# A change to a kernel

A Trainium2 kernel in raw Bass. Each change is traced through the code before it is run; then its result is given, and at the end why.

## The inputs

The reference program's inputs, by name, type and shape:

~~~text
x: float32 [6250, 256]
src: int32 [100000]
dst: int32 [100000]
edge_attr_64: float32 [100000, 64]
L0_gnn_W1: float32 [64, 256]
L0_gnn_b1: float32 [256]
L0_gnn_W2: float32 [256, 256]
L0_gnn_b2: float32 [256]
L0_gnn_U1: float32 [512, 256]
L0_gnn_c1: float32 [256]
L0_gnn_U2: float32 [256, 256]
L0_gnn_c2: float32 [256]
L0_ffn_gate_w: float32 [256, 8]
L0_ffn_gate_b: float32 [8]
L0_ffn_W1: float32 [8, 256, 512]
L0_ffn_b1: float32 [8, 512]
L0_ffn_W2: float32 [8, 512, 256]
L0_ffn_b2: float32 [8, 256]
~~~

## The kernel

This version passes the check below. Parts that the changes do not touch are left out, as marked.

~~~python
import concourse.bass as bass
import numpy as np
from concourse import mybir
from contextlib import ExitStack
F32 = mybir.dt.float32
F32R = mybir.dt.float32r
F16 = mybir.dt.float16
I32 = mybir.dt.int32
ALU = mybir.AluOpType
ACT = mybir.ActivationFunctionType
AX = mybir.AxisListType
P = 128
N_NODES = 6250
N_EDGES = 100000
D = 256
DC = D // P
NRBF = 64
NT = -(-N_NODES // P)
NPAD = NT * P
SUP = 512
ST = SUP // P
NS = -(-N_EDGES // SUP)
EPAD = NS * SUP
HALF_S = NS // 2
WIN = 64
PACK = 1 << 13
AW = NPAD + WIN
GT = 7
NG = NT // GT
GN = GT * P
GH = GN // 2
NE = 8
H = 512
HC = H // P
XB = 512
XT = XB // P
# ... lines 37 to 43 stand in the diff
MSG_SCALE = 2 * H_SCALE
class Alloc:
    def __init__(self, nc, ctx, stage):
        self.nc, self.ctx, self.stage = nc, ctx, stage
    def sb(self, name, shape, dt=F32):
        return self.ctx.enter_context(self.nc.sbuf_tensor(f"{self.stage}_{name}", shape, dt))
    def ps(self, name, shape):
        return self.ctx.enter_context(self.nc.psum_tensor(f"{self.stage}_{name}", shape, F32))
    def sem(self, name):
        return self.ctx.enter_context(self.nc.semaphore(f"{self.stage}_{name}"))
def inverse_root(dve, chain, r, root, v):
    chain(dve.reciprocal(r, root))
    chain(dve.tensor_tensor(root, r, r, ALU.mult))
    chain(dve.tensor_tensor(root, root, v, ALU.mult))
    chain(dve.tensor_scalar(root, root, -0.5, 1.5, ALU.mult, ALU.add))
    chain(dve.tensor_tensor(r, r, root, ALU.mult))
def normalise(nc, x, scaled_h, dst_rows, seg_scratch, seg_table):
    with ExitStack() as ctx:
        a = Alloc(nc, ctx, "norm")
        xin = [a.sb(f"x{i}", [P, GT, D]) for i in range(2)]
# ... lines 64 to 69 left out
        rows = a.sb("dst_rows", [HALF_S, 2, SUP], I32)
        rows_f = a.sb("dst_rows_f", [HALF_S, 2, SUP])
        span = a.sb("span", [HALF_S, 2, 2])
        span_i = a.sb("span_i", [HALF_S, 2, 2], I32)
        flat = a.sb("flat", [1, NS, 2], I32)
        flat_f = a.sb("flat_f", [1, NS])
        zeros = a.sb("zeros", [1, NS])
        upto = a.sb("upto", [1, NS])
        table = a.sb("table", [1, NS, 4], I32)
# ... lines 79 to 81 left out
        rows_in = a.sem("rows_in")
# ... lines 83 to 87 left out
        step = a.sem("vector_step")
# ... lines 89 to 94 left out
        def _(sp):
            sp.dma_start(rows[:], dst_rows).then_inc(rows_in, 16)
            for g in range(NG):
# ... lines 98 to 101 left out
        def _(act):
# ... lines 103 to 106 left out
            for g in range(NG):
# ... lines 108 to 111 left out
                if g == 1:
                    act.wait_ge(table_ready, 1)
                    act.dma_start(seg_table, table[:]).then_inc(table_out, 16)
            act.wait_ge(table_out, 16)
            act.wait_ge(h_out[0], 16 * ((NG + 1) // 2))
            act.wait_ge(h_out[1], 16 * (NG // 2))
        @block.vector
        def _(dve):
            n = [0]
            def link(ins):
                n[0] += 1
                ins.then_inc(step, 1)
                dve.wait_ge(step, n[0])
            def spans():
                dve.wait_ge(rows_in, 16)
# ... lines 127 to 133 left out
            def window_table():
# ... lines 135 to 144 left out
                nc.vector.tensor_copy(table[:, :, 2], upto[:]).then_inc(table_ready, 1)
            spans()
            for g in range(NG):
# ... lines 148 to 156 left out
                nc.vector.tensor_scalar(var[:], mv[:, :, 1], EPS, H_SCALE ** -2, ALU.add, ALU.mult).then_inc(var_ready, 1)
# ... lines 158 to 168 left out
def entry(eng, table, row, column):
    most = (PACK * (NPAD // WIN + 1), NPAD - 1, NS * (NPAD // WIN))[column]
    return eng.value_load(table[0:1, bass.ds(row, 1), column:column + 1].rearrange("o s c -> o (s c)"),
                          min_val=0, max_val=most)
def edges(nc, aggr, rbf, src_cols, dst_cols, scaled_h, seg_table, w1, b1, w2, b2):
    with ExitStack() as ctx:
        a = Alloc(nc, ctx, "edge")
        w1f = a.sb("w1f", [P, D])
        w1hi, w1lo = a.sb("w1hi", [P, D], F32R), a.sb("w1lo", [P, D], F32R)
        w2f = a.sb("w2f", [P, DC, D])
        w2hi, w2lo = a.sb("w2hi", [P, DC, D], F32R), a.sb("w2lo", [P, DC, D], F32R)
        b1c = a.sb("b1c", [P, DC])
# ... lines 181 to 188 left out
        node = a.sb("node", [P, AW])
        table = a.sb("table", [1, NS, 4], I32)
# ... lines 191 to 202 left out
        p1 = a.ps("p1", [P, DC, SUP])
        p2 = [a.ps(f"p2_{i}", [P, ST, D]) for i in range(2)]
        pg = [a.ps(f"pg{i}", [P, DC, 256]) for i in range(2)]
        consts_in = a.sem("consts_in")
# ... lines 207 to 211 left out
        l1_done = a.sem("l1_done")
# ... lines 213 to 215 left out
        l2_done = a.sem("l2_done")
        tanh_done = a.sem("tanh_done")
        rows_in = [a.sem(f"rows_in{i}") for i in range(4)]
# ... lines 219 to 229 left out
        xhi_done = a.sem("xhi_done")
# ... lines 231 to 234 left out
        def _(sp):
            sp.dma_start(src[:], src_cols).then_inc(src_in, 16)
            sp.dma_start(w1f[0:NRBF, :], w1).then_inc(consts_in, 16)
            sp.dma_start(w1f[NRBF:P, :], w1).then_inc(consts_in, 16)
            sp.dma_start(w2f[:], w2.rearrange("(c p) n -> p c n", p=P)).then_inc(consts_in, 16)
            sp.dma_start(b1c[:], b1).then_inc(consts_in, 16)
            sp.dma_start(b2f[0:1, :], b2).then_inc(consts_in, 16)
            sp.dma_start(b2f[32:33, :], b2).then_inc(consts_in, 16)
            sp.dma_start(dst[:], dst_cols).then_inc(consts_in, 16)
            sp.dma_start(table[:], seg_table).then_inc(consts_in, 16)
            sp.dma_start(starts[:], seg_table[0].partition_broadcast(P)).then_inc(consts_in, 16)
            def load(q, u, first):
                if not first:
                    sp.wait_ge(x_split, 2 * q - 2)
                cols = bass.ds(q * (2 * SUP), 2 * SUP)
                sp.dma_start(xr[u][0:NRBF, :], rbf[:, cols]).then_inc(x_in[u], 16)
                sp.dma_start(xr[u][NRBF:P, :], rbf[:, cols]).then_inc(x_in[u], 16)
# ... lines 252 to 257 left out
        def _(pool):
# ... lines 259 to 263 left out
            def gather(k, u, first):
                if not first:
                    pool.wait_ge(msg_done, k - 3)
                nc.gpsimd.tensor_copy(idx[u][:], src[:, bass.ds(k * ST, ST)]).then_inc(idx_copied, 1)
                pool.wait_ge(idx_copied, k + 1)
                pool.sem_inc(idx_seen, 1)
                for t in range(ST):
# ... lines 271 to 273 left out
                    ).then_inc(rows_in[u], 16)
# ... lines 275 to 280 left out
        def _(act):
            act.wait_ge(consts_in, 16 * NCONST)
            def silu(k, u, first):
                act.wait_ge(l1_done, k + 1)
# ... lines 285 to 289 left out
            def round_hi(k, u, first):
                act.wait_ge(silu_done, k + 1)
                if not first:
                    act.wait_ge(l2_done, k - 1)
                nc.scalar.activation(hhi[u][:], hid[u][:], ACT.Copy).then_inc(hi_done, 1)
            def tanh(k, u, first):
                act.wait_ge(l2_done, k + 1)
                if not first:
                    act.wait_ge(mlo_done, k - 1)
                nc.scalar.activation(msg[u][:], p2[u][:], ACT.Tanh, scale=0.5).then_inc(tanh_done, 1)
            def round_msg(k, u, first):
# ... lines 301 to 303 left out
                nc.scalar.activation(mhi[u][:], msg[u % 2][:], ACT.Copy).then_inc(mhi_done, 1)
            def round_x(k, u, first, loaded):
                act.wait_ge(x_in[(u // 2) % 2], loaded)
                if not first:
                    act.wait_ge(l1_done, k - 1)
                part = xr[(u // 2) % 2][:, (u % 2) * SUP:(u % 2 + 1) * SUP]
                nc.scalar.activation(xs[u % 2][:], part, ACT.Copy).then_inc(xhi_done, 1)
            def step(k, u, start, loaded):
# ... lines 312 to 331 left out
        def _(dve):
            n = [0]
            def chain(ins):
                n[0] += 1
                ins.then_inc(prep, 1)
                dve.wait_ge(prep, n[0])
            dve.wait_ge(consts_in, 16 * NCONST)
# ... lines 339 to 353 left out
            def split_x(k, u):
                dve.wait_ge(xhi_done, k + 1)
                part = xr[(u // 2) % 2][:, (u % 2) * SUP:(u % 2 + 1) * SUP]
                nc.vector.tensor_tensor(xs[u % 2][NRBF:P, :], part[NRBF:P, :], xs[u % 2][NRBF:P, :].bitcast(F32),
                                        ALU.subtract).then_inc(x_split, 1)
            def lo(k, u, first):
                dve.wait_ge(hi_done, k + 1)
                if not first:
                    dve.wait_ge(l2_done, k - 1)
                nc.vector.tensor_tensor(hlo[u % 2][:], hid[u % 2][:], hhi[u % 2][:].bitcast(F32),
                                        ALU.subtract).then_inc(lo_done, 1)
            def message(k, u, filled):
                dve.wait_ge(tanh_done, k + 1)
                dve.wait_ge(rows_in[u], filled)
                nc.vector.scalar_tensor_tensor(out=msg[u % 2][:], in0=msg[u % 2][:], scalar=1.0,
                                               in1=ghs[u][:].rearrange("p t d -> p (t d)"),
                                               op0=ALU.add, op1=ALU.mult).then_inc(msg_done, 1)
            def low_msg(k, u, first):
# ... lines 372 to 374 left out
                nc.vector.tensor_tensor(mlo[u][:], msg[u % 2][:], mhi[u][:], ALU.subtract).then_inc(mlo_done, 1)
# ... lines 376 to 383 left out
            def add(k, u, first, word):
                w0 = nc.s_assert_within(word - word // PACK * PACK, 0, NPAD - 1,
                                        skip_runtime_bounds_check_because="it is a node")
# ... lines 387 to 389 left out
                part = aggr[:, :, bass.ds(w0, WIN)]
                nc.vector.tensor_tensor(part, part, pg[u % 2][:, :, 0:WIN], ALU.add).then_inc(sum_added, 1)
                extra(k, u, word)
            def extra(k, u, word):
                with dve.If(word >= PACK):
                    w0 = entry(dve, table, k, 1)
                    before = entry(dve, table, k, 2)
                    with dve.Fori(0, word // PACK) as j:
                        dve.wait_ge(sum_added, k + 1)
                        offset = nc.s_assert_within(
                            j * WIN + WIN, 0, NPAD - 1,
                            skip_runtime_bounds_check_because="it is at most the span of the nodes")
                        start = nc.s_assert_within(
                            w0 + j * WIN + WIN, 0, NPAD - 1,
                            skip_runtime_bounds_check_because="it is at most the superblock's last node")
                        compare(ohx[:], k, offset).then_inc(extra_onehot, 1)
                        dve.wait_ge(extra_sum, before + j + 1)
                        part = aggr[:, :, bass.ds(start, WIN)]
                        nc.vector.tensor_tensor(part, part, pg[u % 2][:, :, 0:WIN], ALU.add)\
                            .then_inc(extra_added, 1)
                        dve.wait_ge(extra_added, before + j + 1)
            def step(k, u, start, filled, ahead=True):
# ... lines 412 to 418 left out
                if start >= 4:
                    word = entry(dve, table, k - 4, 0)
# ... lines 421 to 444 left out
        def _(pe):
            pe.wait_ge(weights_split, 1)
            pe.wait_ge(consts_in, 16 * NCONST)
            mm = nc.tensor.matmul
            def layer1(k, u, first):
# ... lines 450 to 456 left out
                last.then_inc(l1_done, 1)
            def layer2(k, u, first):
# ... lines 459 to 461 left out
                for t in range(ST):
                    out = p2[u % 2][:, t, :]
                    mm(out, one[:], b2parts[:], start=True, stop=False)
                    for c in range(DC):
                        hi = hhi[u % 2][:, c, t * P:(t + 1) * P]
                        lo = hlo[u % 2][:, c, t * P:(t + 1) * P]
# ... lines 468 to 470 left out
                last.then_inc(l2_done, 1)
            def segment(k, u, one_hot):
                for c in range(DC):
                    for t in range(ST):
                        part = slice(t * D + c * P, t * D + (c + 1) * P)
# ... lines 476 to 485 left out
            def extra(k, u, word):
                with pe.If(word >= PACK):
                    before = entry(pe, table, k, 2)
                    with pe.Fori(0, word // PACK) as j:
                        pe.wait_ge(extra_onehot, before + j + 1)
                        segment(k, u, ohx).then_inc(extra_sum, 1)
                    pe.wait_ge(extra_added, before + word // PACK)
            def step(k, u, start):
# ... lines 494 to 496 left out
                if start >= 4:
                    word = entry(pe, table, k - 4, 0)
# ... lines 499 to 512 left out
def nodes(nc, aggr, route, x, scaled_h, x1_rows, lists, results, u1, c1, u2, c2, gate_w, gate_b):
    slot_a, slot_b, weight_a, weight_b, fill, _, _ = route
    with ExitStack() as ctx:
        a = Alloc(nc, ctx, "node")
        BF = mybir.dt.bfloat16
        zeros = a.sb("zeros", [P, 1, D])
# ... lines 519 to 524 left out
        ident = a.sb("ident", [P, P])
# ... lines 526 to 555 left out
        pt = a.ps("pt", [P, 2, 512])
# ... lines 557 to 562 left out
        consts_in = a.sem("consts_in")
# ... lines 564 to 568 left out
        turned = a.sem("turned")
# ... lines 570 to 594 left out
        def rows(ap, g):
            return ap[bass.ds(g * GN, GN), :].rearrange("(t p) d -> p t d", p=P)
        @block.sync
        def _(sp):
            sp.dma_start(u1f[:], u1.rearrange("(c p) n -> p c n", p=P)).then_inc(consts_in, 16)
            sp.dma_start(u2f[:], u2.rearrange("(c p) n -> p c n", p=P)).then_inc(consts_in, 16)
            sp.dma_start(gw[:], gate_w.rearrange("(c p) n -> p c n", p=P)).then_inc(consts_in, 16)
            sp.dma_start(c1c[:], c1).then_inc(consts_in, 16)
            sp.dma_start(c2r[:], c2.partition_broadcast(P)).then_inc(consts_in, 16)
            sp.dma_start(gb[:], gate_b.partition_broadcast(P)).then_inc(consts_in, 16)
            def load(g, u, early):
                if not early:
                    sp.wait_ge(x1_done, g - 1)
                sp.dma_start(xg[u][:], rows(x, g)).then_inc(x_in[u], 16)
                sp.dma_start(hg[u][:], rows(scaled_h, g)).then_inc(x_in[u], 16)
            def clear(g):
                out = results[bass.ds(g * (CLEAR * P), CLEAR * P), :].rearrange("(t p) d -> p t d", p=P)
                sp.dma_start(out, zeros[:].broadcast_to([P, CLEAR, D])).then_inc(cleared, 16)
            def store(g, u):
                clear(g)
                sp.wait_ge(x1_done, g + 1)
                sp.dma_start(rows(x1_rows, g), x1[u][:]).then_inc(x1_out[u], 16)
# ... lines 617 to 627 left out
            sp.wait_ge(cleared, 16 * NG)
            sp.wait_ge(x1_out[0], 16 * ((NG + 1) // 2))
            sp.wait_ge(x1_out[1], 16 * (NG // 2))
        @block.gpsimd
        def _(pool):
            nc.gpsimd.memset(ident[:], 0.0).then_inc(mask_zero, 1)
# ... lines 634 to 636 left out
            nc.gpsimd.memset(zeros[:], 0.0).then_inc(masks, 1)
# ... lines 638 to 644 left out
            def scatter(g, u):
                pool.wait_ge(slots_done, g + 1)
                pool.sem_inc(slots_seen, 1)
# ... lines 648 to 656 left out
            pool.wait_ge(f_sent[0], 16 * 2 * GT * ((NG + 1) // 2))
            pool.wait_ge(f_sent[1], 16 * 2 * GT * (NG // 2))
# ... lines 659 to 665 left out
        def _(act):
            act.wait_ge(consts_in, 16 * NCONST)
            def copy(n, out):
                act.wait_ge(turned, n + 1)
# ... lines 670 to 678 left out
            def step(k, u):
# ... lines 680 to 704 left out
        def _(pe):
            mm = nc.tensor.matmul
            pe.wait_ge(consts_in, 16 * NCONST)
            pe.wait_ge(masks, 5)
            pe.wait_ge(prep, 1)
            def turn(n, tiles, c):
# ... lines 711 to 715 left out
                last.then_inc(turned, 1)
# ... lines 717 to 754 left out
            def step(k, u, next_loaded):
# ... lines 756 to 799 left out
        def _(dve):
            dve.wait_ge(consts_in, 16 * NCONST)
            nc.vector.tensor_scalar(u1f[:, 0:DC, :], u1f[:, 0:DC, :], 1 / H_SCALE, None, ALU.mult)
            nc.vector.tensor_scalar(u1f[:, DC:, :], u1f[:, DC:, :], 1 / MSG_SCALE, None, ALU.mult).then_inc(prep, 1)
# ... lines 804 to 808 left out
            def linker(sem, g, per_group):
                n = [0]
                def link(ins):
                    n[0] += 1
                    assert n[0] <= per_group
                    ins.then_inc(sem, 1)
                    dve.wait_ge(sem, g * per_group + n[0])
                return link
            def base(g, u, loaded):
                link = linker(base_links, g, 2)
                dve.wait_ge(x_in[u], loaded)
                if not isinstance(g, int) or g >= 2:
                    dve.wait_ge(x1_out[u], (g // 2) * 16 if isinstance(g, int) else (loaded - 32) // 2)
                    dve.wait_ge(f_sent[u], (g // 2) * (32 * GT) if isinstance(g, int) else (loaded - 32) * GT)
# ... lines 823 to 832 left out
            def norm(g, u):
# ... lines 834 to 838 left out
                dve.sem_inc(stats_seen, 1)
# ... lines 840 to 855 left out
            def shift(g):
# ... lines 857 to 861 left out
                nc.vector.tensor_tensor(logit[:], logit[:], top[:].unsqueeze(2).broadcast_to([P, GT, NE]),
                                        ALU.subtract).then_inc(shift_done, 1)
            def router(g):
# ... lines 865 to 871 left out
                other = prob[:].unsqueeze(2).broadcast_to(wide)
                own = prob[:].unsqueeze(3).broadcast_to(wide)
                nc.vector.tensor_tensor(beats[:], other, own, ALU.is_gt)
                link(nc.vector.tensor_tensor(ties[:], other, own, ALU.is_equal))
                link(nc.vector.tensor_tensor(ties[:], ties[:], lower[:].unsqueeze(1).broadcast_to(wide), ALU.mult))
                link(nc.vector.tensor_tensor(beats[:], beats[:], ties[:], ALU.add))
                link(nc.vector.tensor_reduce(rank[:], beats[:], AX.X, ALU.add))
# ... lines 879 to 881 left out
                tiles = bass.ds(g * GT, GT)
                link(nc.vector.tensor_tensor(pick[:], first[:], prob[:], ALU.mult))
                nc.vector.tensor_reduce(weight_a[:, tiles], pick[:], AX.X, ALU.add)
                link(nc.vector.tensor_tensor(rank[:], second[:], prob[:], ALU.mult))
                nc.vector.tensor_reduce(weight_b[:, tiles], rank[:], AX.X, ALU.add)
            def route(g, u):
                link = linker(route_links, g, 3)
                dve.wait_ge(place_done, g + 1)
                link(nc.vector.tensor_tensor(place[:], pplace.rearrange("p (t e) -> p t e", e=NE),
                                             fill[:].unsqueeze(1).broadcast_to([P, GT, NE]), ALU.add))
                nc.vector.tensor_tensor(fill[:], fill[:], ptotal, ALU.add)
                nc.vector.tensor_tensor(first[:], first[:], place[:], ALU.mult)
                link(nc.vector.tensor_tensor(second[:], second[:], place[:], ALU.mult))
                nc.vector.tensor_reduce(slot_f[:, 0, :], first[:], AX.X, ALU.add)
                link(nc.vector.tensor_reduce(slot_f[:, 1, :], second[:], AX.X, ALU.add))
                tiles = bass.ds(g * GT, GT)
                nc.vector.tensor_copy(slot_a[:, tiles], slot_f[:, 0, :])
                nc.vector.tensor_copy(slot_b[:, tiles], slot_f[:, 1, :])
# ... lines 900 to 902 left out
            def step(k, u, next_loaded):
                fixed = isinstance(k, int)
                if not fixed or k >= 1:
                    shift(k - 1)
                if not fixed or k < NG:
                    update(k, u)
                if not fixed or k >= 1:
                    router(k - 1)
                if not fixed or k < NG:
                    norm(k, u)
                if not fixed or k >= 1:
                    route(k - 1, 1 - u)
                if not fixed or k < NG - 1:
                    base(k + 1, 1 - u, next_loaded)
            base(0, 0, 32)
            step(0, 0, 32)
            step(1, 1, 64)
            with dve.Fori(1, LOOPS) as i:
                for u in range(2):
                    step(i * 2 + u, u, i * 32 + (32 if u == 0 else 64))
            for k in range(NG - 1, NG + 1):
                step(k, k % 2, None)
def experts(nc, route, lists, results, w1, b1, w2, b2):
    slot_a, slot_b, _, _, fill, index_a, index_b = route
    with ExitStack() as ctx:
        a = Alloc(nc, ctx, "exp")
        count = a.sb("count", [P, NE])
# ... lines 930 to 964 stand in the diff
        xhi_done = a.sem("xhi_done")
        xlo_done = a.sem("xlo_done")
        l1_done = a.sem("l1_done")
        gelu_done = a.sem("gelu_done")
# ... lines 969 to 1019 stand in the diff
            nc.gpsimd.memset(ident[:], 0.0).then_inc(ident_done, 1)
# ... lines 1021 to 1058 stand in the diff
            def chain(ins):
                n[0] += 1
                ins.then_inc(prep, 1)
                dve.wait_ge(prep, n[0])
# ... lines 1063 to 1142 stand in the diff
                        mm(p1[:, j, :], hi, xhi[:, c, :], start=c == 0, stop=False)
                        mm(p1[:, j, :], hi, xlo[:, c, :], start=False, stop=False)
# ... lines 1145 to 1165 stand in the diff
        a = Alloc(nc, ctx, "comb")
        x1 = [a.sb(f"x1_{i}", [P, GT, D]) for i in range(2)]
        ya = [a.sb(f"ya{i}", [P, GT, D]) for i in range(2)]
        yb = [a.sb(f"yb{i}", [P, GT, D]) for i in range(2)]
        x1_in = [a.sem(f"x1_in{i}") for i in range(2)]
        y_in = [a.sem(f"y_in{i}") for i in range(2)]
        half_done = a.sem("half_done")
        sum_done = a.sem("sum_done")
        sent = [a.sem(f"sent{i}") for i in range(2)]
        block = ctx.enter_context(nc.Block())
        x_v = x1_rows.rearrange("(g t p) d -> g p t d", p=P, t=GT)
        o_v = out.rearrange("(g t p) d -> g p t d", p=P, t=GT)
        @block.sync
        def _(sp):
            for g in range(NG):
                if g >= 2:
                    sp.wait_ge(sent[g % 2], 16 * (g // 2))
                sp.dma_start(x1[g % 2][:], x_v[g]).then_inc(x1_in[g % 2], 16)
        @block.gpsimd
        def _(pool):
            for g in range(NG):
                if g >= 2:
                    pool.wait_ge(sum_done, g - 1)
                for t in range(GT):
                    for slot, y in ((index_a, ya), (index_b, yb)):
                        nc.gpsimd.indirect_dma_start(
                            out=y[g % 2][:, t, :], out_offset=None, in_=results,
                            in_offset=bass.IndirectOffsetOnAxis(ap=slot[:, g * GT + t:g * GT + t + 1], axis=0),
                        ).then_inc(y_in[g % 2], 16)
        @block.vector
        def _(dve):
            for g in range(NG):
                dve.wait_ge(x1_in[g % 2], 16 * (g // 2 + 1))
                dve.wait_ge(y_in[g % 2], 16 * 2 * GT * (g // 2 + 1))
                for step, (weight, y) in enumerate(((weight_a, ya), (weight_b, yb))):
                    for t in range(GT):
                        tile = g * GT + t
                        last = nc.vector.scalar_tensor_tensor(
                            out=x1[g % 2][:, t, :], in0=y[g % 2][:, t, :], scalar=weight[:, tile:tile + 1],
                            in1=x1[g % 2][:, t, :], op0=ALU.mult, op1=ALU.add)
                    if step == 0:
# ... lines 1207 to 1210 left out
        def _(act):
            for g in range(NG):
                act.wait_ge(sum_done, g + 1)
                act.dma_start(o_v[g], x1[g % 2][:]).then_inc(sent[g % 2], 16)
            act.wait_ge(sent[0], 16 * ((NG + 1) // 2))
            act.wait_ge(sent[1], 16 * (NG // 2))
def build(nc, x, src_cols, dst_cols, dst_rows, rbf, w1, b1, w2, b2, u1, c1, u2, c2,
          gate_w, gate_b, ew1, eb1, ew2, eb2, out):
    scaled_h = nc.dram_tensor("scaled_h", (NPAD, D), F32, kind="Internal").ap()
    seg_scratch = nc.dram_tensor("seg_scratch", (NS, 2), I32, kind="Internal").ap()
    seg_table = nc.dram_tensor("seg_table", (1, NS, 4), I32, kind="Internal").ap()
    x1_rows = nc.dram_tensor("x1_rows", (NPAD, D), F32, kind="Internal").ap()
    lists = nc.dram_tensor("lists", (NE * LIST, D), F32, kind="Internal").ap()
    results = nc.dram_tensor("results", (RES, D), F32, kind="Internal").ap()
    with ExitStack() as ctx:
        a = Alloc(nc, ctx, "all")
        route = (a.sb("slot_a", [P, NT]), a.sb("slot_b", [P, NT]),
                 a.sb("weight_a", [P, NT]), a.sb("weight_b", [P, NT]), a.sb("fill", [P, NE]),
                 a.sb("index_a", [P, NT], I32), a.sb("index_b", [P, NT], I32))
        with ExitStack() as inner:
            aggr = inner.enter_context(nc.sbuf_tensor("aggr", [P, DC, AW], F32))
            normalise(nc, x, scaled_h, dst_rows, seg_scratch, seg_table)
            edges(nc, aggr, rbf, src_cols, dst_cols, scaled_h, seg_table, w1, b1, w2, b2)
            nodes(nc, aggr, route, x, scaled_h, x1_rows, lists, results, u1, c1, u2, c2, gate_w, gate_b)
        experts(nc, route, lists, results, ew1, eb1, ew2, eb2)
        combine(nc, route, x1_rows, results, out)
def kernel(**inputs):
# ... lines 1238 to 1240 left out
    def padded(a, rows, value=0):
        return np.concatenate([a, np.full((rows - a.shape[0], *a.shape[1:]), value, a.dtype)])
    src = padded(v["src"], EPAD)
    dst = padded(v["dst"], EPAD, NPAD - 1)
    arrays = {
        "x": padded(v["x"], NPAD),
        "src_cols": src.reshape(NS * ST, P).T,
        "dst_cols": dst.reshape(NS * ST, P).T,
        "dst_rows": dst.reshape(2, HALF_S, SUP).transpose(1, 0, 2),
        "rbf": padded(v["edge_attr_64"], EPAD).T,
        "w1": v["L0_gnn_W1"],
        "b1": v["L0_gnn_b1"].reshape(DC, P).T,
        "w2": v["L0_gnn_W2"],
        "b2": v["L0_gnn_b2"].reshape(1, D),
        "u1": v["L0_gnn_U1"],
        "c1": v["L0_gnn_c1"].reshape(DC, P).T,
        "u2": v["L0_gnn_U2"],
        "c2": v["L0_gnn_c2"],
        "gate_w": v["L0_ffn_gate_w"],
        "gate_b": v["L0_ffn_gate_b"],
# ... lines 1261 to 1267 stand in the diff
    for name, a in arrays.items():
        feeds[f"in_{name}"] = np.ascontiguousarray(a)
        args.append(nc.dram_tensor(f"in_{name}", a.shape, mybir.dt.from_np(a.dtype), kind="ExternalInput").ap())
    out = nc.dram_tensor("out", (NPAD, D), F32, kind="ExternalOutput").ap()
    build(nc, *args, out)
    result = run_bass_kernel_spmd(nc, [feeds], core_ids=[0])
    return result.results[0]["out"][:N_NODES]
~~~

## The check

Each version is built for the chip and then run in the instruction-level simulator with its race detector on. The run must end, and the outputs must be finite and agree with the reference within bounds. A version can fail by a data race, a semaphore race, a deadlock, NaN or inf, wrong values, a read of memory that it has not written, or a refusal by the build. The simulator fills memory that was never written with NaN and refuses most reads of bytes that still belong to an earlier tile. The race detector takes semaphore waits and drains, with what follows from them, as order. Queue order serves between TensorE's matmuls and transposes, except in the row-tile case below; on another engine it does not order a compute instruction's write after an earlier compute instruction's read, whatever the distance. It also counts as data races, when nothing orders them, two engines on one PSUM bank and 32-partition quadrant, reads included; two matmuls from different row tiles of one tiling mode into one bank and quadrant; and two Pool instructions in which different Q7 cores both read or both write the same 16 partitions, the cores being counted from each operand's start partition. A wait on an engine's compute instruction covers its earlier compute instructions. Most reads of SBUF or PSUM bytes last written under another tensor's name are refused, padding included.

## Change 1, to the kernel above

~~~diff
--- before.py
+++ after.py
@@ -37,7 +37,9 @@
 LIST = NPAD + XB
 MOST = -(-NPAD // XB)
 ALL = 2 * NPAD // XB + NE
-CLEAR = -(-ALL * XB // (NG * P))
+LISTED = 1 << MOST.bit_length()
+WHY = "ALL blocks hold two rows per node however they are routed"
+CLEAR = -(-(ALL + 1) * XB // (NG * P))
 RES = CLEAR * NG * P
 EPS = 1e-5
 H_SCALE = 512.0
@@ -930,35 +932,41 @@
         count_i = a.sb("count_i", [P, NE], I32)
         blocks_i = a.sb("blocks_i", [P, NE], I32)
         blocks_f = a.sb("blocks_f", [P, NE])
+        packed = a.sb("packed", [P, NE])
         upto = a.sb("upto", [P, NE])
         nought = a.sb("nought", [P, NE])
         shift = a.sb("shift", [P, NE])
-        moved = [a.sb(f"moved{i}", [P, NT]) for i in range(2)]
-        table = a.sb("table", [P, NE, 4], I32)
+        moved = [[a.sb(f"moved{c}{i}", [P, NT]) for i in range(2)] for c in "ab"]
+        table = a.sb("table", [P, NE, 2], I32)
         zeros = a.sb("zeros", [P, XT, D])
         ident = a.sb("ident", [P, P])
-        w1f = a.sb("w1f", [P, DC, H])
-        w2f = a.sb("w2f", [P, HC, D])
+        w1f = [a.sb(f"w1f{i}", [P, DC, H]) for i in range(2)]
+        w2f = [a.sb(f"w2f{i}", [P, HC, D]) for i in range(2)]
         w1hi = [a.sb(f"w1hi{i}", [P, DC, H], F32R) for i in range(2)]
         w1lo = [a.sb(f"w1lo{i}", [P, DC, H], F32R) for i in range(2)]
         w2hi = [a.sb(f"w2hi{i}", [P, HC, D], F32R) for i in range(2)]
         w2lo = [a.sb(f"w2lo{i}", [P, HC, D], F32R) for i in range(2)]
         b1c = a.sb("b1c", [P, NE, HC])
-        b2r = a.sb("b2r", [P, NE, D])
+        b2c = a.sb("b2c", [P, NE, DC])
         rows = a.sb("rows", [P, XT, D])
         xhi, xlo = a.sb("xhi", [P, DC, XB], F32R), a.sb("xlo", [P, DC, XB], F32R)
         g = a.sb("g", [P, HC, XB])
         ghi, glo = a.sb("ghi", [P, HC, XB], F32R), a.sb("glo", [P, HC, XB], F32R)
+        yt = a.sb("yt", [P, DC, XB])
         y = a.sb("y", [P, XT, D])
-        pt = a.ps("pt", [P, DC, XB])
+        px = a.ps("px", [P, 2, 512])
+        pt = px[:].rearrange("p b n -> p (b n)").rearrange("p (c n) -> p c n", c=DC)
+        py = px[:].rearrange("p b n -> p (b n)").rearrange("p (t d) -> p t d", d=D)
         p1 = a.ps("p1", [P, HC, XB])
-        p2 = a.ps("p2", [P, XT, D])
+        p2 = a.ps("p2", [P, DC, XB])
         consts_in = a.sem("consts_in")
         zero_done = a.sem("zero_done")
         ident_done = a.sem("ident_done")
         table_done = a.sem("table_done")
-        tails_out = a.sem("tails_out")
-        w_in = a.sem("w_in")
+        upto_done = a.sem("upto_done")
+        tails_out = [a.sem(f"tails_out{i}") for i in range(2)]
+        tails_seen = a.sem("tails_seen")
+        w_in = [a.sem(f"w_in{i}") for i in range(2)]
         w_split = a.sem("w_split")
         rows_in = a.sem("rows_in")
         turned = a.sem("turned")
@@ -969,51 +977,61 @@
         ghi_done = a.sem("ghi_done")
         glo_done = a.sem("glo_done")
         l2_done = a.sem("l2_done")
+        yt_done = a.sem("yt_done")
+        returned = a.sem("returned")
         y_done = a.sem("y_done")
         y_seen = a.sem("y_seen")
         y_out = a.sem("y_out")
+        y_free = a.sem("y_free")
         prep = a.sem("prep")
+        index_links = a.sem("index_links")
         split_step = a.sem("split_step")
         block = ctx.enter_context(nc.Block())
         def entry(eng, e, column, most):
             return eng.value_load(table[0:1, bass.ds(e, 1), column:column + 1].rearrange("o s c -> o (s c)"),
                                   min_val=0, max_val=most)
-        def each_block(eng, e, body):
-            blocks = entry(eng, e, 0, MOST)
+        def blocks_of(eng, e):
+            word = entry(eng, e, 0, ALL * LISTED + MOST)
+            before = nc.s_assert_within(word // LISTED, 0, ALL, skip_runtime_bounds_check_because=WHY)
+            blocks = nc.s_assert_within(word & (LISTED - 1), 0, MOST,
+                                        skip_runtime_bounds_check_because="NPAD rows fill MOST blocks")
+            return blocks, before
+        def each_block(eng, blocks, before, body):
             with eng.If(blocks > 0):
-                before = entry(eng, e, 1, ALL)
                 with eng.Fori(0, blocks) as q:
-                    m = nc.s_assert_within(before + q, 0, ALL - 1, skip_runtime_bounds_check_because=
-                                           "ALL blocks hold two rows per node however they are routed")
+                    m = nc.s_assert_within(before + q, 0, ALL - 1, skip_runtime_bounds_check_because=WHY)
                     body(m, q)
+        def all_blocks(eng):
+            blocks, before = blocks_of(eng, NE - 1)
+            return nc.s_assert_within(before + blocks, 0, ALL, skip_runtime_bounds_check_because=WHY)
+        def two_on(e):
+            return nc.s_assert_within((e + 2) & (NE - 1), 0, NE - 1,
+                                      skip_runtime_bounds_check_because="it is a remainder by NE")
         @block.sync
         def _(sp):
-            sp.dma_start(b1c[:], b1).then_inc(consts_in, 16)
-            sp.dma_start(b2r[:], b2.partition_broadcast(P)).then_inc(consts_in, 16)
+            def tail(e, u):
+                row = entry(sp, e, 1, NPAD)
+                out = lists[bass.ds(row + e * LIST, XB), :].rearrange("(t p) d -> p t d", p=P)
+                sp.dma_start(out, zeros[:]).then_inc(tails_out[u], 16)
+            def load(m, row):
+                sp.wait_ge(turned, m + 1)
+                sp.dma_start(rows[:], lists[bass.ds(row, XB), :].rearrange("(t p) d -> p t d", p=P))\
+                    .then_inc(rows_in, 16)
             sp.wait_ge(zero_done, 1)
             sp.wait_ge(table_done, 1)
-            for e in range(NE):
-                row = entry(sp, e, 2, NPAD)
-                out = lists[bass.ds(row + e * LIST, XB), :].rearrange("(t p) d -> p t d", p=P)
-                sp.dma_start(out, zeros[:]).then_inc(tails_out, 16)
-            def weights(e):
-                sp.dma_start(w1f[:], w1[bass.ds(e * D, D), :].rearrange("(c p) n -> p c n", p=P)).then_inc(w_in, 16)
-                sp.dma_start(w2f[:], w2[bass.ds(e * H, H), :].rearrange("(c p) n -> p c n", p=P)).then_inc(w_in, 16)
-            def load(m, row):
-                sp.wait_ge(turned, m)
-                sp.dma_start(rows[:], lists[bass.ds(row, XB), :].rearrange("(t p) d -> p t d", p=P))\
-                    .then_inc(rows_in, 16)
-            weights(0)
-            sp.wait_ge(tails_out, 16 * NE)
-            with sp.Fori(0, NE) as e:
-                sp.wait_ge(w_split, e + 1)
-                more = nc.s_assert_within(
-                    e + 1 - (e + 1) // NE, 0, NE - 1,
-                    skip_runtime_bounds_check_because="e < NE; the last load is of expert NE - 1 again")
-                weights(more)
-                each_block(sp, e, lambda m, q: load(m, e * LIST + q * XB))
-            load(entry(sp, NE - 1, 1, ALL) + entry(sp, NE - 1, 0, MOST), 0)
-            sp.wait_ge(w_in, 32 * (NE + 1))
+            for e in range(2):
+                tail(e, e)
+            with sp.Fori(0, NE // 2) as i:
+                for u in range(2):
+                    e = i * 2 + u
+                    blocks, before = blocks_of(sp, e)
+                    sp.wait_ge(tails_out[u], i * 16 + 16)
+                    sp.sem_inc(tails_seen, 1)
+                    each_block(sp, blocks, before, lambda m, q: load(m, e * LIST + q * XB))
+                    tail(two_on(e), u)
+            load(all_blocks(sp), 0)
+            for u in range(2):
+                sp.wait_ge(tails_out[u], 16 * (NE // 2 + 1))
         @block.gpsimd
         def _(pool):
             nc.gpsimd.memset(zeros[:], 0.0).then_inc(zero_done, 1)
@@ -1021,38 +1039,80 @@
             pool.wait_ge(ident_done, 1)
             nc.gpsimd.affine_select(out=ident[:], in_=ident[:], compare_op=ALU.not_equal, fill=1.0, base=0,
                                     pattern=[[-1, P]], channel_multiplier=1).then_inc(ident_done, 1)
+            pool.sem_inc(y_free, 1)
+            n = [0]
+            def link(ins):
+                n[0] += 1
+                ins.then_inc(index_links, 1)
+                pool.wait_ge(index_links, n[0])
+            pool.wait_ge(upto_done, 1)
+            link(nc.gpsimd.tensor_scalar(shift[:], upto[:], 1.0, float(XB), ALU.add, ALU.mult))
+            for e in range(NE - 1, 0, -1):
+                link(nc.gpsimd.tensor_tensor(shift[:, e:e + 1], shift[:, e:e + 1], shift[:, e - 1:e], ALU.subtract))
+            link(nc.gpsimd.tensor_scalar(shift[:, 1:NE], shift[:, 1:NE], float(LIST), None, ALU.subtract))
+            pairs = ((slot_a, moved[0]), (slot_b, moved[1]))
+            for slot, (total, part) in pairs:
+                last = nc.gpsimd.tensor_scalar(total[:], slot[:], shift[:, 0:1], None, ALU.add)
+            link(last)
+            for e in range(1, NE):
+                for slot, (total, part) in pairs:
+                    last = nc.gpsimd.tensor_scalar(part[:], slot[:], float(e * LIST), shift[:, e:e + 1],
+                                                   ALU.is_ge, ALU.mult)
+                link(last)
+                for slot, (total, part) in pairs:
+                    last = nc.gpsimd.tensor_tensor(total[:], total[:], part[:], ALU.add)
+                link(last)
+            nc.gpsimd.tensor_copy(index_a[:], moved[0][0][:])
+            nc.gpsimd.tensor_copy(index_b[:], moved[1][0][:])
             pool.wait_ge(table_done, 1)
-            def store(m, row):
-                pool.wait_ge(y_done, m + 1)
+            def store(m):
+                pool.wait_ge(y_done, m + 2)
                 pool.sem_inc(y_seen, 1)
-                pool.dma_start(results[bass.ds(row, XB), :].rearrange("(t p) d -> p t d", p=P), y[:])\
+                pool.dma_start(results[bass.ds(m * XB, XB), :].rearrange("(t p) d -> p t d", p=P), y[:])\
                     .then_inc(y_out, 16)
+                pool.wait_ge(y_out, m * 16 + 16)
+                pool.sem_inc(y_free, 1)
             with pool.Fori(0, NE) as e:
-                each_block(pool, e, lambda m, q: store(m, m * XB))
-            total = entry(pool, NE - 1, 1, ALL) + entry(pool, NE - 1, 0, MOST)
-            pool.wait_ge(y_out, total * 16)
+                each_block(pool, *blocks_of(pool, e), lambda m, q: store(m))
+            store(all_blocks(pool))
         @block.scalar
         def _(act):
+            def weights(e, u):
+                act.dma_start(w1f[u][:], w1[bass.ds(e * D, D), :].rearrange("(c p) n -> p c n", p=P))\
+                    .then_inc(w_in[u], 16)
+                act.dma_start(w2f[u][:], w2[bass.ds(e * H, H), :].rearrange("(c p) n -> p c n", p=P))\
+                    .then_inc(w_in[u], 16)
+            weights(0, 0)
+            weights(1, 1)
+            act.dma_start(b1c[:], b1).then_inc(consts_in, 16)
+            act.dma_start(b2c[:], b2).then_inc(consts_in, 16)
             act.wait_ge(consts_in, 32)
             act.wait_ge(table_done, 1)
+            def column(bias, e, c):
+                return bias[:, bass.ds(e, 1), c:c + 1].rearrange("p o c -> p (o c)")
             def round_x(m):
-                act.wait_ge(turned, m + 1)
-                act.wait_ge(l1_done, m * HC)
-                nc.scalar.activation(xhi[:], pt[:], ACT.Copy).then_inc(xhi_done, 1)
+                act.wait_ge(turned, m + 2)
+                nc.scalar.activation(xhi[:], pt, ACT.Copy).then_inc(xhi_done, 1)
             def body(m, e):
-                for c in range(HC):
-                    act.wait_ge(l1_done, m * HC + c + 1)
-                    act.wait_ge(glo_done, m * HC)
-                    nc.scalar.activation(g[:, c, :], p1[:, c, :], ACT.Gelu,
-                                         bias=b1c[:, bass.ds(e, 1), c:c + 1].rearrange("p o c -> p (o c)"))\
+                for j in range(HC):
+                    act.wait_ge(l1_done, m * HC + j + 1)
+                    act.wait_ge(glo_done, m * HC + 1)
+                    nc.scalar.activation(g[:, j, :], p1[:, j, :], ACT.Gelu, bias=column(b1c, e, j))\
                         .then_inc(gelu_done, 1)
-                    act.wait_ge(gelu_done, m * HC + c + 1)
-                    act.wait_ge(l2_done, m)
-                    nc.scalar.activation(ghi[:, c, :], g[:, c, :], ACT.Copy).then_inc(ghi_done, 1)
                 round_x(m + 1)
+                act.wait_ge(l2_done, m + 2)
+                for c in range(DC):
+                    last = nc.scalar.activation(yt[:, c, :], p2[:, c, :], ACT.Identity, bias=column(b2c, e, c))
+                last.then_inc(yt_done, 1)
             round_x(0)
-            with act.Fori(0, NE) as e:
-                each_block(act, e, lambda m, q: body(m, e))
+            with act.Fori(0, NE // 2) as i:
+                for u in range(2):
+                    e = i * 2 + u
+                    act.wait_ge(w_split, e + 1)
+                    weights(two_on(e), u)
+                    each_block(act, *blocks_of(act, e), lambda m, q: body(m, e))
+            for u in range(2):
+                act.wait_ge(w_in[u], 32 * (NE // 2 + 1))
         @block.vector
         def _(dve):
             n = [0]
@@ -1063,80 +1123,82 @@
             for e in range(NE):
                 last = nc.vector.tensor_scalar(count[:, e:e + 1], fill[:, e:e + 1], float(e * LIST), None,
                                                ALU.subtract)
+            nc.vector.memset(nought[:], 0.0)
             chain(last)
-            chain(nc.vector.tensor_copy(count_i[:], count[:]))
+            nc.vector.tensor_copy(table[:, :, 1], count[:])
             chain(nc.vector.tensor_scalar(blocks_f[:], count[:], float(XB - 1), None, ALU.add))
             chain(nc.vector.tensor_copy(blocks_i[:], blocks_f[:]))
             chain(nc.vector.tensor_scalar(blocks_i[:], blocks_i[:], XB.bit_length() - 1, None,
                                           ALU.logical_shift_right))
             chain(nc.vector.tensor_copy(blocks_f[:], blocks_i[:]))
-            chain(nc.vector.memset(nought[:], 0.0))
             chain(nc.vector.tensor_tensor_scan(upto[:], blocks_f[:], nought[:], 0.0, ALU.add, ALU.add))
-            chain(nc.vector.tensor_tensor(upto[:], upto[:], blocks_f[:], ALU.subtract))
-            nc.vector.tensor_copy(table[:, :, 0], blocks_i[:])
-            nc.vector.tensor_copy(table[:, :, 2], count_i[:])
-            nc.vector.tensor_copy(table[:, :, 1], upto[:]).then_inc(table_done, 1)
+            nc.vector.tensor_tensor(upto[:], upto[:], blocks_f[:], ALU.subtract).then_inc(upto_done, 1)
+            dve.wait_ge(upto_done, 1)
+            chain(nc.vector.tensor_scalar(packed[:], upto[:], float(LISTED), None, ALU.mult))
+            chain(nc.vector.tensor_tensor(packed[:], packed[:], blocks_f[:], ALU.add))
+            nc.vector.tensor_copy(table[:, :, 0], packed[:]).then_inc(table_done, 1)
+            nc.vector.memset(yt[:], 0.0).then_inc(yt_done, 1)
+            for start in (xlo_done, glo_done, y_done):
+                dve.sem_inc(start, 1)
             dve.wait_ge(table_done, 1)
-            dve.wait_ge(consts_in, 32)
-            def split(e, u, loaded, step):
-                dve.wait_ge(w_in, loaded)
-                nc.vector.tensor_copy(w1hi[u][:], w1f[:])
-                nc.vector.tensor_copy(w2hi[u][:], w2f[:]).then_inc(split_step, 1)
+            def split(u, loaded, step):
+                dve.wait_ge(w_in[u], loaded)
+                nc.vector.tensor_copy(w1hi[u][:], w1f[u][:])
+                nc.vector.tensor_copy(w2hi[u][:], w2f[u][:]).then_inc(split_step, 1)
                 dve.wait_ge(split_step, step)
-                nc.vector.tensor_tensor(w1lo[u][:], w1f[:], w1hi[u][:].bitcast(F32), ALU.subtract)
-                nc.vector.tensor_tensor(w2lo[u][:], w2f[:], w2hi[u][:].bitcast(F32), ALU.subtract)\
+                nc.vector.tensor_tensor(w1lo[u][:], w1f[u][:], w1hi[u][:].bitcast(F32), ALU.subtract)
+                nc.vector.tensor_tensor(w2lo[u][:], w2f[u][:], w2hi[u][:].bitcast(F32), ALU.subtract)\
                     .then_inc(w_split, 1)
             def x_low(m):
                 dve.wait_ge(xhi_done, m + 1)
-                dve.wait_ge(l1_done, m * HC)
-                nc.vector.tensor_tensor(xlo[:], pt[:], xhi[:].bitcast(F32), ALU.subtract).then_inc(xlo_done, 1)
-            def body(m, e):
-                for c in range(HC):
-                    dve.wait_ge(ghi_done, m * HC + c + 1)
-                    dve.wait_ge(l2_done, m)
-                    nc.vector.tensor_tensor(glo[:, c, :], g[:, c, :], ghi[:, c, :].bitcast(F32), ALU.subtract)\
+                nc.vector.tensor_tensor(xlo[:], pt, xhi[:].bitcast(F32), ALU.subtract).then_inc(xlo_done, 1)
+            def leave(m):
+                dve.wait_ge(returned, m + 1)
+                dve.wait_ge(y_free, m + 1)
+                nc.vector.tensor_copy(y[:], py).then_inc(y_done, 1)
+            def body(m):
+                for j in range(HC):
+                    dve.wait_ge(gelu_done, m * HC + j + 1)
+                    nc.vector.tensor_copy(ghi[:, j, :], g[:, j, :]).then_inc(ghi_done, 1)
+                    dve.wait_ge(ghi_done, m * HC + j + 1)
+                    nc.vector.tensor_tensor(glo[:, j, :], g[:, j, :], ghi[:, j, :].bitcast(F32), ALU.subtract)\
                         .then_inc(glo_done, 1)
                 x_low(m + 1)
-                dve.wait_ge(l2_done, m + 1)
-                dve.wait_ge(y_out, m * 16)
-                nc.vector.tensor_tensor(y[:], p2[:], b2r[:, bass.ds(e, 1), :].broadcast_to([P, XT, D]),
-                                        ALU.add).then_inc(y_done, 1)
-            chain(nc.vector.tensor_scalar(shift[:], upto[:], float(XB), None, ALU.mult))
-            for e in range(NE - 1, 0, -1):
-                chain(nc.vector.tensor_tensor(shift[:, e:e + 1], shift[:, e:e + 1], shift[:, e - 1:e],
-                                              ALU.subtract))
-            chain(nc.vector.tensor_scalar(shift[:, 1:NE], shift[:, 1:NE], float(LIST), None, ALU.subtract))
-            for slot, index in ((slot_a, index_a), (slot_b, index_b)):
-                chain(nc.vector.tensor_copy(moved[0][:], slot[:]))
-                for e in range(1, NE):
-                    chain(nc.vector.tensor_scalar(moved[1][:], slot[:], float(e * LIST), shift[:, e:e + 1],
-                                                  ALU.is_ge, ALU.mult))
-                    chain(nc.vector.tensor_tensor(moved[0][:], moved[0][:], moved[1][:], ALU.add))
-                chain(nc.vector.tensor_copy(index[:], moved[0][:]))
-            split(0, 0, 32, 1)
+                leave(m)
+            split(0, 32, 1)
             x_low(0)
             with dve.Fori(0, NE // 2) as i:
                 for u in range(2):
                     e = i * 2 + u
-                    dve.wait_ge(l2_done, entry(dve, e, 1, ALL))
-                    split(e + 1, (u + 1) % 2, e * 32 + 64, e + 2)
-                    each_block(dve, e, lambda m, q: body(m, e))
+                    blocks, before = blocks_of(dve, e)
+                    dve.wait_ge(l2_done, before + 1)
+                    split(1 - u, i * 32 + (32 if u == 0 else 64), e + 2)
+                    each_block(dve, blocks, before, lambda m, q: body(m))
+            leave(all_blocks(dve))
         @block.tensor
         def _(pe):
             mm = nc.tensor.matmul
+            pe.sem_inc(turned, 1)
+            pe.sem_inc(l2_done, 1)
             pe.wait_ge(ident_done, 2)
             pe.wait_ge(table_done, 1)
             def turn(m):
                 pe.wait_ge(rows_in, m * 16 + 16)
-                pe.wait_ge(xlo_done, m)
+                if not isinstance(m, int):
+                    pe.wait_ge(y_done, m)
                 for c in range(DC):
                     for t in range(XT):
                         last = nc.tensor.transpose(pt[:, c, t * P:(t + 1) * P], rows[:, t, c * P:(c + 1) * P],
                                                    ident[:])
                 last.then_inc(turned, 1)
+            def turn_back(m):
+                for t in range(XT):
+                    for c in range(DC):
+                        last = nc.tensor.transpose(py[:, t, c * P:(c + 1) * P], yt[:, c, t * P:(t + 1) * P],
+                                                   ident[:])
+                last.then_inc(returned, 1)
             def body(m, u):
-                pe.wait_ge(xlo_done, m + 1)
-                pe.wait_ge(gelu_done, m * HC)
+                pe.wait_ge(xlo_done, m + 2)
                 for j in range(HC):
                     for c in range(DC):
                         hi, lo = (w[u][:, c, j * P:(j + 1) * P] for w in (w1hi, w1lo))
@@ -1145,21 +1207,30 @@
                         last = mm(p1[:, j, :], lo, xhi[:, c, :], start=False, stop=c == DC - 1)
                     last.then_inc(l1_done, 1)
                 turn(m + 1)
-                pe.wait_ge(glo_done, m * HC + HC)
-                pe.wait_ge(y_done, m)
-                for t in range(XT):
-                    for j in range(HC):
-                        hi, lo = (x[:, j, t * P:(t + 1) * P] for x in (ghi, glo))
-                        mm(p2[:, t, :], hi, w2hi[u][:, j, :], start=j == 0, stop=False)
-                        mm(p2[:, t, :], hi, w2lo[u][:, j, :], start=False, stop=False)
-                        last = mm(p2[:, t, :], lo, w2hi[u][:, j, :], start=False, stop=j == HC - 1)
+                pe.wait_ge(yt_done, m + 1)
+                for j in range(HC):
+                    if j == HC - 1:
+                        pe.wait_ge(xlo_done, m + 3)
+                        turn_back(m)
+                    pe.wait_ge(glo_done, m * HC + j + 2)
+                    for c in range(DC):
+                        hi, lo = (w[u][:, j, c * P:(c + 1) * P] for w in (w2hi, w2lo))
+                        mm(p2[:, c, :], hi, ghi[:, j, :], start=j == 0, stop=False)
+                        mm(p2[:, c, :], hi, glo[:, j, :], start=False, stop=False)
+                        last = mm(p2[:, c, :], lo, ghi[:, j, :], start=False, stop=j == HC - 1)
                 last.then_inc(l2_done, 1)
             turn(0)
             with pe.Fori(0, NE // 2) as i:
                 for u in range(2):
                     e = i * 2 + u
+                    blocks, before = blocks_of(pe, e)
                     pe.wait_ge(w_split, e + 1)
-                    each_block(pe, e, lambda m, q: body(m, u))
+                    each_block(pe, blocks, before, lambda m, q: body(m, u))
+            total = all_blocks(pe)
+            pe.wait_ge(yt_done, total + 1)
+            pe.wait_ge(xlo_done, total + 2)
+            pe.wait_ge(y_done, total + 1)
+            turn_back(total)
 def combine(nc, route, x1_rows, results, out):
     _, _, weight_a, weight_b, _, index_a, index_b = route
     with ExitStack() as ctx:
@@ -1261,7 +1332,7 @@
         "ew1": v["L0_ffn_W1"].reshape(NE * D, H),
         "eb1": v["L0_ffn_b1"].reshape(NE, HC, P).transpose(2, 0, 1),
         "ew2": v["L0_ffn_W2"].reshape(NE * H, D),
-        "eb2": v["L0_ffn_b2"],
+        "eb2": v["L0_ffn_b2"].reshape(NE, DC, P).transpose(2, 0, 1),
     }
     nc = bacc.Bacc("TRN2", target_bir_lowering=False, num_devices=1)
     feeds, args = {}, []
~~~

### Trace

1. The diff, in order.
 - Constants: `LISTED`, `WHY`, and `CLEAR` for one more block.
 - Tensors: `packed`, two pairs of `moved`, a two-column `table`, `w1f`/`w2f` doubled, `b2c` for `b2r`, `yt`. PSUM `px` is viewed as `pt` and `py`, and `p2` becomes [P, DC, XB].
 - Semaphores: `upto_done`, `tails_out[2]`, `tails_seen`, `w_in[2]`, `yt_done`, `returned`, `y_free`, `index_links`.
 - SP: tails two experts ahead.
 - Pool: index arithmetic, and a store one block late.
 - ACT: weight loads, Gelu, bias into `yt`.
 - DVE: packed table, `ghi`, `leave`.
 - PE: transposed layer 2 and `turn_back`.
 - Host: `eb2` reshaped.

2. Sizes. NPAD=6272, MOST=13, ALL=24+8=32, LISTED=16. CLEAR=ceil(33*512/896)=19, so RES=17024 rows. The last store, at m=32, ends at row 16896 and fits. Packed words reach at most 32*16+13=525, the declared maximum. PSUM: `px` 2 banks, `p1` 4, `p2` 2, which is exactly 8. `pt[:, c]` is one bank and `py[:, t]` half of one. Large SBUF tensors come to about 100 KiB, far below the limit.

3. Table setup. `chain(last)` is attached to the last count instruction although `memset(nought)` follows it. Is `nought` ready for the scan? Later chained waits on DVE cover the memset. `upto` is subtracted in place, its increment is waited on, and afterwards it is only read, so Pool and DVE do not clash. `table[:, :, 1]` precedes the instruction carrying `table_done`, so both columns are covered.

4. The late store. `turn_back(m)` waits `yt_done >= m+1`, so it transposes block m-1, or the memset zeros at m=0. `leave(m)` gives `y_done` m+2, and `store(m)` waits for that and writes row m*512. Block k therefore lies at (k+1)*512. Pool's `shift` is (upto+1)*512, then differences minus LIST. A slot e*LIST+r sums to (upto[e]+1)*512+r, which matches. Each producing pair is linked before its reader, and pointer scalars are fp32 [P,1].

5. `px` is shared by two uses. Before `turn(m+1)`, body m has waited `xlo_done >= m+2`; with the initial 1, that is `x_low(m)` complete, and `x_low(m)` follows ACT's read through `xhi_done`. `turn(m+1)` waits `y_done >= m+1`, which is `leave(m-1)`. Before `turn_back(m)`, `xlo_done >= m+3` means `x_low(m+1)` is complete. At m=0 the values are 2, 1, 3; at m=10 they are 12, 11, 13. The final `turn_back(total)` waits total+2 on `xlo_done` and total+1 on `y_done`, covering `x_low(total)` and `leave(total-1)`. No bank is met by two engines here.

6. Removed waits. PE no longer waits `gelu_done` before layer 1. Is `p1` still being read? At j=3 the previous body waited `glo_done >= m*4+5`, which needs Gelu 4 of block m. The write of `ghi`, now on DVE, no longer waits `l2_done`. Its `gelu_done` wait needs `l1_done` of the same block, and those matmuls follow the earlier layer 2; the Trainium skill's TensorE page says matmuls complete in program order. `g` is protected by `glo_done >= m*4+1`. `xhi` is rewritten only after `l1_done` m*4+4. All of these close.

7. `yt` and `p2`. ACT writes `yt` after `l2_done >= m+2`; `turn_back(m)` precedes that increment on PE. PE starts layer 2 only after `yt_done >= m+1`, so ACT's earlier read of `p2` is over. `yt_done` has two incrementing engines, the DVE memset and ACT. Can ACT satisfy the first wait? ACT's first increment needs `l2_done` 2, which lies beyond PE's wait for 1, so no.

8. Layer 2 values. `w2[:, j, c*P:(c+1)*P]` is K by output column and `ghi[:, j, :]` is K by row, so `p2[:, c, :]` holds features by rows. The start flag falls on the first matmul in each bank at j=0. The two open groups are in separate banks, and `turn_back` clears bits only in `px`. Bias [P, NE, DC] from the reshape matches feature c*128+p. The transposes restore rows by D.

9. Weights. `w_in[0]` totals 32 at first and 160 after four trips. DVE asks u=0: `w_in[1] >= 32i+32`; u=1: `w_in[0] >= 32i+64`, last 160. ACT reloads buffer u after `w_split >= e+1`, when expert e has been split. `w1hi[1-u]` is overwritten after `l2_done >= before+1`, all of expert e-1's blocks. This closes for experts 0, 3 and 7.

10. Progress. In body m, PE needs rows of m+1; SP's load waits `turned >= m+2`, given by `turn(m)`. ACT does `round_x(m+1)` before waiting for layer 2, and DVE does `x_low(m+1)` before `leave(m)`. `leave(m)` needs `y_free` m+1: 1 initially, then one per store. Pool's `store(m-1)` needs only `leave(m-1)`. The last block's `turn(total)` receives SP's final load. No cycle appears.

11. Tails. `tails_out[u]` is 16 after the first tail, then waited at 16i+16, 80 at the end. On the last trip `two_on` wraps to experts 0 and 1, writing zeros again at rows `count` and beyond. Reads of those experts completed long before if later experts have blocks, since each load waits `turned`. The last dummy `load(all_blocks(sp), 0)` reads list 0 rows 0 to 511 with no wait on the repeated tail. It overlaps only if count[0] < 512; the mean count is 12544/8=1568. No wait on `tails_out[0]` stands between the two DMAs, and whether their rows overlap depends on the routing data.

12. Remaining points. The final `index_a` and `index_b` copies on Pool carry no increment and are read by `combine` in the next block. Their order rests on the block boundary, whose behaviour is not printed. The `&` on register expressions is new among the printed lines, and nothing printed shows a refusal. `y` is rewritten only after its DMA's full 16, because `y_free` follows the `y_out` wait.

13. Weighing. No certain fault was found. The residual risks are the repeated tail against the dummy load with a very small expert 0, the unsignalled index copies, and expression support. The riskiest new access is `turn_back` into the banks of `pt`, closed by `pe.wait_ge(xlo_done, m + 3)` together with `pe.wait_ge(y_done, m)` inside `turn`. The forecast is that the version passes.

Verdict before the run: it passes the check (chance of passing: 77 in 100).

### Result

The version passed the check.

## Why change 1 passed

A near version failed with a data race:

~~~text
PsumBankConflict: PSUM bank conflict (core 0): PE WRITE(exp_px) and the earlier DVE READ(exp_px) both use PSUM bank 0, partitions 0-31, and nothing orders them: the earlier instruction is DVE instruction #2218 and engine PE is only synchronized with DVE instructions through #2217.
Prior Instruction I-6462 : DVE TensorCopy wait:S[exp_y_free]>=R[DVE_tmp_6458] out=[dt.float32@exp_y_set:[[1024, 128], [1, 1024]]] in=[dt.float32@exp_px_set:[[1024, 128], [1, 1024]]]  update:S[exp_y_done]++1
[cut]
~~~

From that version to this one (the hunks that bear on the fault; 7 others are left out):

~~~diff
--- before.py
+++ after.py
@@ -1224,4 +1230,5 @@
             pe.wait_ge(yt_done, total + 1)
             pe.wait_ge(xlo_done, total + 2)
+            pe.wait_ge(y_done, total + 1)
             turn_back(total)
 def combine(nc, route, x1_rows, results, out):
~~~

The easiest place to break is the last `turn_back(total)`, which writes both banks of `px` after the loop. Inside the loop, `turn(m + 1)` waits `y_done >= m+1`, so `leave(m-1)` has read `py` before `turn_back(m)` writes. After the last block, m = total-1, PE has only waited for `y_done >= total`, which is `leave(total-2)`; no further `turn` runs.

The other two final waits do not close this. `yt_done >= total+1` is met by ACT. `xlo_done >= total+2` is met by `x_low(total)`, which DVE issues just before `leave(total-1)`. The added `pe.wait_ge(y_done, total + 1)` is met by `leave(total-1)`, counting the initial increment.

The near version lacks exactly that line. Its message names a DVE TensorCopy from `exp_px` that waits on `exp_y_free` and increments `exp_y_done`, which is `leave`. PE was synchronized through #2217 and the copy is #2218; #2217 is likely `x_low(total)`. The seven other hunks are not printed; the note above the diff says that they do not bear on the fault.

The deciding rule is in the message and in the Trainium skill's PSUM page: a PE write and a DVE read of one bank and quadrant must be ordered.

On a chip. No chip run of this version is shown, and a pass in the simulator leaves that open.

The trace in hindsight. The forecast was right. Step 5 decided it: it gives the final `turn_back(total)` two of its waits, total+2 on `xlo_done` and total+1 on `y_done`, and names `x_low(total)` and `leave(total-1)`. Step 13 names only the in-loop pair of waits as the riskiest place, while the near version broke after the loop. 

The pass settles for the check the doubts of step 12, the block boundary before `combine` and the `&` on register expressions. The doubt of step 11, the repeated tail against the dummy load, did not show with this routing; count[0] is not printed, and no run with it known to be below 512 is shown. Step 12 rested on unprinted behaviour of the block boundary and builder.

To carry over. When a change delays a stage by one block and adds a drain after the loop, check that the drain repeats every wait that the loop body got from a neighbouring call, here the `y_done` wait inside `turn`, for each reader of the shared PSUM banks.
